# A change to a kernel

A Trainium2 kernel in raw Bass. Each change is traced through the code before it is run; then its result is given, and at the end why.

## The inputs

From the reference program:

~~~python
kernel_name = 'mk_decoder_postln_d1_seqx_r8_9a57c4'
~~~

The reference program's inputs, by name, type and shape:

~~~text
x: float32 [2, 256, 512]
ctx_4096: float32 [2, 512, 512]
L0_attn_ln_w: float32 [512]
L0_attn_ln_b: float32 [512]
L0_attn_Wq: float32 [512, 512]
L0_attn_Wk: float32 [128, 512]
L0_attn_Wv: float32 [128, 512]
L0_attn_Wo: float32 [512, 512]
L0_xattn_x1_scale: float32 [1]
L0_xattn_x1_zp: float32 [1]
L0_xattn_x2_scale: float32 [1]
L0_xattn_x2_zp: float32 [1]
L0_ffn_gate_qweight: int32 [64, 1376]
L0_ffn_gate_scales: float32 [4, 1376]
L0_ffn_gate_qzeros: int32 [4, 172]
L0_ffn_gate_g_idx: int32 [512]
L0_ffn_up_qweight: int32 [64, 1376]
L0_ffn_up_scales: float32 [4, 1376]
L0_ffn_up_qzeros: int32 [4, 172]
L0_ffn_up_g_idx: int32 [512]
L0_ffn_down_qweight: int32 [172, 512]
L0_ffn_down_scales: float32 [10, 512]
L0_ffn_down_qzeros: int32 [10, 64]
L0_ffn_down_g_idx: int32 [1376]
~~~

## The kernel

This version passes the check below. Parts that the changes do not touch are left out, as marked.

~~~python
from contextlib import ExitStack
import concourse.bass as bass
from concourse import mybir
F32, BF16, FP16, I32 = mybir.dt.float32, mybir.dt.bfloat16, mybir.dt.float16, mybir.dt.int32
ALU, ACT, AX = mybir.AluOpType, mybir.ActivationFunctionType, mybir.AxisListType
P = 128
B, S, D = 2, 256, 512
TILES = B * S // P
TPB = S // P
DC = D // P
HEADS, KV, DH = 32, 8, 16
REP = HEADS // KV
QKC = (HEADS + KV) * DH // P
WQ, WK, WV = 0, HEADS * DH, (HEADS + KV) * DH
WALL = (HEADS + 2 * KV) * DH
HALF = P // 2
QKW = P + HALF
SET = 8
SETS = HEADS // SET
PAIRS = SET // 2
KROWS = 4 * DH + 2
INTER = 1376
FC = -(-INTER // P)
GU, GD = D // P, INTER // P
MAGIC = 12582912.0
QB = 127.0
LN_EPS = 1e-5
ACT_MIN = 1e-5
PIECES = [(0, 512), (512, 512), (1024, INTER - 1024)]
def fwidth(j):
    return min(P, INTER - j * P)
def down_rows(j):
    if j < 8:
        return j, 8
    if j < 10:
        return 1024 + (j - 8), 2
    return 1280, 1
def gather_units():
    return [("gu", (m, c, p)) for p in range(len(PIECES)) for m in (1, 0) for c in range(DC)] + \
           [("down", j) for j in range(FC)]
def post_steps(b):
    return [(k, b) for k in ("attn_max", "attn_round", "attn_T", "attn_proj", "attn_ln", "ln_round", "ln_T",
                             "ctx_mm", "ctx_ln", "x2_T")]
SLOTS = B * SETS * PAIRS
MAX_LEAD = 8
SPLIT_END_AT = 4
CTX_REST_AT = 12
GU_SLOTS = 16
POST_FIRST, POST_END = 2, 8
DOWN_FIRST = 4
FFN_FIRST, FFN_EARLY = 8, 8
FILL = (1, 1, 0, 2, 1, 1, 1, 1, 1, 2)
DOWN_EARLY = 1
DOWN_CUTS = [(0, 4), (4, 8), (8, FC)]
def spread(steps, first, last):
    return [(first + n * (last - first) // len(steps), step) for n, step in enumerate(steps)]
def make_plan():
    ctx = [("ctx_op", (b, part, k)) for b in range(B) for part in range(2) for k in range(4)]
    plan = [("const", 0), ("wsum", 0), ("ln1_stats", 0), ("ln1", 0), ("xqT", 0), ("xqT", 1), ("ln1_stats", 1),
            ("wscale", 0), ("ln1", 1)] + ctx[:3] + [("xqT", 2)] + ctx[3:4] + [("xqT", 3)] + ctx[4:10] + \
           [("weights", 0), ("rowscale", 0), ("rowscale", 1), ("indices", 0)]
    ctx = ctx[10:]
    between = [("v", t) for t in range(TILES)] + [("onehots", n) for n in range(3)]
    for b in range(B):
        for c in (QKC - 1, *range(QKC - 1)):
            plan += [("qk", (b, c))] + between[:1]
            between = between[1:]
            if (b, c) in ((1, QKC - 4), (1, QKC - 3), (1, QKC - 2)):
                plan += [("scale_power", c - (QKC - 4))] + ctx[:1]
                ctx = ctx[1:]
    plan += [("qk_end", 0)]
    plan += [("split", 0)] + ctx[:2] + [("ints", 0)]
    ctx = ctx[2:]
    maxima = [("max", (s, q, pair)) for s in range(B * SETS) for q in range(TPB) for pair in range(PAIRS)]
    def max_steps(first, last):
        out = []
        for kind, (s, q, pair) in maxima[first:last]:
            out.append((kind, (s, q, pair)))
            if (q, pair) == (0, 0) and s >= 1:
                out.append(("maxT", s - 1))
            if pair == PAIRS - 1:
                out.append(("max_end", (s, q)))
        if first < len(maxima) <= last:
            out.append(("maxT", B * SETS - 1))
        return out
    extra = {z: [] for z in range(SLOTS + 1)}
    gather = gather_units()
    gu, down = gather[:6 * 4], gather[6 * 4:]
    half = SLOTS // B
    for z, step in spread(gu, 0, GU_SLOTS) + spread(post_steps(0), half + POST_FIRST, half + POST_END) + \
            spread(down, max(GU_SLOTS, half + DOWN_FIRST), SLOTS):
        extra[z].append(step)
    ffn = [("ffn", (0, j)) for j in range(FC)]
    for z, step in spread(ffn[:FFN_EARLY], half + FFN_FIRST, SLOTS):
        extra[z].append(step)
    ffn = ffn[FFN_EARLY:]
    lead = max_steps(0, 2 * MAX_LEAD)
    for n, step in enumerate(lead):
        plan += [step]
        if n == SPLIT_END_AT:
            plan += [("split_end", 0)]
        elif n == CTX_REST_AT:
            plan += ctx
    for z in range(SLOTS):
        ms = max_steps(2 * (z + MAX_LEAD), 2 * (z + MAX_LEAD) + 2)
        st, e, values = [("st", (z // 2, z % 2))], [x for x in extra[z] if x[0] != "ffn"], []
        if z % 2 == 0 and z >= 2:
            values += [("pv", z // 2 - 1)]
# ... lines 109 to 119 left out
    fill = ffn[:]
    for u in range(TPB):
        fill += [("down_mm", (0, u, c)) for c in range(3)] + [("down_out", (0, u))]
    for n, step in enumerate(post):
        plan += [step] + fill[:FILL[n]]
        fill = fill[FILL[n]:]
# ... lines 126 to 133 left out
    for step in plan:
        if step[0] in ("gu", "down"):
            out += late + [("pre", step)]
            late = [step]
        elif step[0] in ("max", "norm", "attn_max", "attn_proj", "ctx_mm"):
            out += [step] + late
            late = []
        elif step[0] in ("st", "ffn", "down_mm"):
# ... lines 142 to 146 left out
def decoder_layer(nc, x, ctx, wT, woT, ln_w, ln_b, qscal, gidx, sc_all, zq_all, qg, qu, qd, cst, shifts, out):
    plan = make_plan()
    with ExitStack() as stack:
        def sb(name, shape, dt):
            return stack.enter_context(nc.sbuf_tensor(name, shape, dt))
        def sem(name):
            return stack.enter_context(nc.semaphore(name))
# ... lines 154 to 157 left out
        region_a = sb("region_a", [P, FC * 2 * S], F32)
        w_raw = region_a[:, 0:DC * WALL].rearrange("p (c n) -> p c n", c=DC)
# ... lines 160 to 168 left out
                           for n in range(2))
        wo_q = sb("wo_q", [P, DC, D], BF16)
        qk_stack = sb("qk_stack", [P, B, HEADS + KV, S], FP16)
        w_f32 = region_a[:, FC * 2 * S - 2 * D - 128:FC * 2 * S - 128].rearrange("p (a n) -> p a n", a=2)
        w_down = [region_a[:, FC * S + j * D:FC * S + (j + 1) * D] for j in range(DOWN_EARLY)] + \
                 [qk_stack[:, :, :, :].rearrange("p b h t -> p (b h t)")[:, 2 * j * D:2 * (j + 1) * D].bitcast(F32)
                  for j in range(FC - DOWN_EARLY)]
        probs = sb("probs", [P, 2, PAIRS * 2 * S], F32)
# ... lines 177 to 213 left out
        row_s = sb("row_s", [P, TILES, 4], F32)
# ... lines 215 to 221 left out
        ones = probs_flat[:, 2 * D - P:2 * D]
        diag = probs_flat[:, 0:TILES * P].rearrange("p (u t) -> p u t", u=TILES)
        w_abs = probs_flat[:, DC * D:2 * DC * D].rearrange("p (c n) -> p c n", c=DC)
        def w_halves(m, c, piece):
            n0, nn = PIECES[piece]
            both = w_gu[:, m, c, n0:n0 + nn].bitcast(FP16)
            return both[:, 0:nn], both[:, nn:2 * nn]
        def tmp16(u):
            return tmp[:, u, 0, 0:D // 2].bitcast(BF16)
# ... lines 231 to 234 left out
        inv_n = small[:, 4:8]
        wsum = small[:, 8:12]
        wmean = small[:, 12:16]
        wscale = small[:, 16:20]
# ... lines 239 to 248 left out
        st_bank = stack.enter_context(nc.psum_tensor("st_bank", [P, 4, 512], F32))
        dve_bank = [stack.enter_context(nc.psum_tensor(f"dve_bank{i}", [P, 512], F32)) for i in range(2)]
        pv_bank = stack.enter_context(nc.psum_tensor("pv_bank", [P, 512], F32))
        act_bank = stack.enter_context(nc.psum_tensor("act_bank", [P, 512], F32))
        in_x, in_w, in_wo = [sem(f"in_x{b}") for b in range(B)], sem("in_w"), sem("in_wo")
# ... lines 254 to 256 left out
        dve_step = sem("dve_step")
        pool_step = sem("pool_step")
        pair_full, pair_free = sem("pair_full"), [sem(f"pair_free{a}") for a in range(2)]
        bank_full, bank_free = sem("bank_full"), sem("bank_free")
        abank_full, abank_done = sem("abank_full"), sem("abank_done")
        wsum_ready, wscale_ready, w_scaled = sem("wsum_ready"), sem("wscale_ready"), sem("w_scaled")
        w_ready = sem("w_ready")
        const_ready = sem("const_ready")
        var_ready, rstd_ready = sem("var_ready"), sem("rstd_ready")
        norm_ready, scaled_ready = sem("norm_ready"), sem("scaled_ready")
        diag_ready, vscale_ready = sem("diag_ready"), sem("vscale_ready")
        rowq_ready = sem("rowq_ready")
        halves_ready = sem("halves_ready")
        scratch_ready = [[sem(f"scratch_ready{b}_{g}") for g in range(3)] for b in range(B)]
# ... lines 271 to 290 left out
        scratch = nc.dram_tensor("qk_scratch", [B, QKC, 2, P, S], FP16, kind="Internal").ap()
        units = gather_units()
        qk_steps = [i for kind, i in plan if kind == "qk"]
        st_items, n = {}, 0
        for kind, i in plan:
# ... lines 296 to 299 left out
        for kind, i in plan:
            if kind == "ffn":
                ffn_items[i] = n
            if kind in ("wscale", "rowscale", "qk", "ctx_sum", "max", "norm", "ffn") or \
                    (kind == "scale_power" and i >= 1) or (kind == "down_mm" and i[0] > 0 and i[2] == 0):
                n += 1
            if kind in ("attn_proj", "ctx_mm"):
                n += TPB
        def wait_taken(eng, item):
            eng.wait_ge(pair_free[item % 2], item // 2 + 1)
        def wait_exp(eng, n, part):
            wait_taken(eng, st_items["st", (n, part)])
        block = stack.enter_context(nc.Block())
        taken = {}
        n = 0
        for kind, i in plan:
# ... lines 316 to 319 left out
        def unit_size(unit):
            kind, i = unit
            return (P, PIECES[i[2]][1]) if kind == "gu" else (fwidth(i), D)
        class Ring:
            def __init__(self, slots):
                self.n, self.slots = 0, slots
            def fill(self, eng, free):
                if self.n >= self.slots:
                    eng.wait_ge(free, self.n - self.slots + 1)
                self.n += 1
                return (self.n - 1) % self.slots
            def take(self, eng, full):
                self.n += 1
                eng.wait_ge(full, self.n)
                return (self.n - 1) % self.slots
        class Pairs:
            def __init__(self):
                self.n = 0
            def fill(self, pe):
                if self.n >= 2:
                    pe.wait_ge(pair_free[self.n % 2], self.n // 2)
                self.n += 1
                return (self.n - 1) % 2
            def take(self, eng=None):
                self.n += 1
                if eng is not None:
                    eng.wait_ge(pair_full, self.n)
                return (self.n - 1) % 2
        @block.sync
        def _(sp):
            xt = x.rearrange("b (u p) d -> p (b u) d", p=P)
            sp.dma_start(state[:, 0:TPB, :], xt[:, 0:TPB, :]).then_inc(in_x[0], 16)
            sp.dma_start(gb[:, 0, :], ln_w.partition_broadcast(P)).then_inc(in_gb, 16)
            sp.dma_start(gb[:, 1, :], ln_b.partition_broadcast(P)).then_inc(in_gb, 16)
            sp.dma_start(ident[:, :], cst[:, 0:P]).then_inc(in_cst, 16)
            sp.dma_start(w_raw, wT).then_inc(in_w, 16)
            sp.dma_start(state[:, TPB:, :], xt[:, TPB:, :]).then_inc(in_x[1], 16)
            sp.dma_start(wo_raw, woT).then_inc(in_wo, 16)
            sp.dma_start(scal[:, :], qscal).then_inc(in_s, 16)
# ... lines 359 to 364 left out
            for kind, i in plan:
                if kind == "qk":
# ... lines 367 to 381 left out
                    if c == QKC - 2:
                        sp.wait_ge(scratch_ready[b][2], 16 * (QKC - 2))
                        for r, dst in rows:
                            sp.dma_start(dst[:, SET:HEADS, :].rearrange("d (c j) t -> d c (j t)", j=SET),
                                         scratch[b, 1:QKC - 1, r // 2].rearrange("c (d j) t -> d c (j t)", d=DH)).then_inc(stack_ready[b][1], 16)
                if kind == "weights":
                    for b in range(B):
                        sp.dma_start(ctx_raw[:, b, :, :], ctx[:, b, :, :]).then_inc(in_ctx[b], 16)
                if kind == "rowscale" and i == B - 1:
                    sp.wait_ge(w_ready, 2)
                    sp.dma_start(s_f32[0:96, :], sc_all).then_inc(in_sc, 16)
                    sp.dma_start(packed[0], qg).then_inc(in_q, 16)
                    sp.dma_start(packed[1], qu).then_inc(in_q, 16)
                    sp.dma_start(packed_down[:, :, :], qd).then_inc(in_qd, 16)
                if kind == "maxT":
                    s = i
                    sp.wait_ge(abank_done, taken["maxT", s, s])
                    b, h0 = s // SETS, SET * (s % SETS)
                    for a in range(2):
# ... lines 401 to 410 left out
        def _(pe):
            ring, aring, pairs = Ring(2), Ring(1), Pairs()
            rows = [0]
            def transpose_rows(k, t=None):
                if t is None:
                    rows[0] += 1
                    pe.wait_ge(rowq_ready, rows[0])
                else:
                    pe.wait_ge(x1_cast, t + 1)
                aring.fill(pe, abank_done)
                dst = act_bank[:, 0:D // 2].bitcast(BF16)
                src = tmp16(k)
                for c in range(DC):
                    last = pe.transpose(dst[:, c * P:(c + 1) * P], src[:, c * P:(c + 1) * P], ident16[:, :])
                last.then_inc(abank_full, 1)
            for kind, i in plan:
                if kind == "wscale":
                    pe.wait_ge(wsum_ready, 4)
                    k = ring.fill(pe, bank_free)
                    pe.matmul(dve_bank[k][:, 0:4], ones[:, :], wsum, start=True, stop=True).then_inc(bank_full, 1)
                if kind == "xqT":
                    if i == 0:
                        pe.wait_ge(const_ready, 1)
                    transpose_rows(i % TPB)
                if kind == "rowscale":
                    b = i
                    pe.wait_ge(diag_ready, b + 1)
                    k = ring.fill(pe, bank_free)
                    for u in range(TPB):
                        last = pe.matmul(dve_bank[k][:, u * P:(u + 1) * P], ones[:, :], diag[:, TPB * b + u, :], start=True, stop=True)
                    last.then_inc(bank_full, 1)
                if kind == "qk":
                    b, c = i
# ... lines 444 to 538 left out
                if kind == "pv":
                    n = i
                    s, kc = n // TPB, n % TPB
                    b, g0 = s // SETS, (SET * (s % SETS)) // REP
                    if n == 0:
                        pe.wait_ge(abank_done, taken["v", TILES - 1, TILES - 1])
                    if kc == 0 and s >= 1:
                        pe.wait_ge(oT_ready, s)
                    wait_exp(pe, n, 0)
# ... lines 548 to 638 left out
        def _(act):
            aring, pairs = Ring(1), Pairs()
            rows_scaled = [0]
            def scale_rows(src):
                for u in range(TPB):
                    rows_scaled[0] += 1
                    act.wait_ge(norm_ready, rows_scaled[0])
                    act.activation(tmp[:, u, 1, :], src(u), ACT.Copy, scale=amax[:, u, 2:3]).then_inc(scaled_ready, 1)
            def evacuate_rows(t):
                aring.take(act, abank_full)
                act.activation(rowT[:, :, t * P:(t + 1) * P],
                               act_bank[:, 0:D // 2].bitcast(BF16).rearrange("p (c t) -> p c t", c=DC),
                               ACT.Copy).then_inc(abank_done, 1)
            def cast(n):
                kk, nn = unit_size(units[n])
                act.wait_ge(unpacked, n + 1)
                if n >= 2:
                    wait_taken(act, st_items[units[n - 2]])
                act.activation(nib16[0:kk, n % 2, 0:nn], nibbles[0:kk, n % 2, 0:nn], ACT.Copy).then_inc(nib_ready, 1)
            for j in range(SET):
                act.dma_start(trig[j::SET, :, :].rearrange("d a t -> d (a t)"), cst[0:DH, P:P + 2 * S]).then_inc(in_trig, 16)
            for kind, i in plan:
                if kind == "wsum":
                    act.wait_ge(in_w, 16)
                    for n, (a, e) in enumerate(((WQ, WK), (WK, WV), (WV, WALL))):
                        act.activation(w_abs[:, :, 0:e - a], w_raw[:, :, a:e], ACT.Abs,
                                       accum_out=wsum[:, n:n + 1]).then_inc(wsum_ready, 1)
                        act.wait_ge(wsum_ready, n + 1)
                    act.wait_ge(in_wo, 16)
                    act.activation(w_abs[:, :, :], wo_raw, ACT.Abs, accum_out=wsum[:, 3:4]).then_inc(wsum_ready, 1)
                if kind == "wscale":
                    act.wait_ge(wscale_ready, 1)
                    turned = w_turn.rearrange("p (k c d j) -> p k c j d", k=DC, c=QKC, j=SET)
                    raw = w_raw[:, :, 0:WV].rearrange("p k (c j d) -> p k c j d", c=QKC, j=SET)
                    for kc in range(DC):
                        act.activation(turned[:, kc, 0:QKC - 1, :, :], raw[:, kc, 0:QKC - 1, :, :], ACT.Copy, scale=wscale[:, 0:1])
                    act.activation(turned[:, :, QKC - 1, :, :], raw[:, :, QKC - 1, :, :], ACT.Copy, scale=wscale[:, 1:2])
                    act.activation(w_raw[:, :, WV:WALL], w_raw[:, :, WV:WALL], ACT.Copy, scale=wscale[:, 2:3]).then_inc(w_scaled, 1)
                    act.activation(wo_raw, wo_raw, ACT.Copy, scale=wscale[:, 3:4]).then_inc(w_scaled, 1)
                if kind == "xqT":
                    evacuate_rows(i)
                if kind == "qk":
# ... lines 681 to 684 left out
                if kind == "v":
                    aring.take(act, abank_full)
                    act.wait_ge(vscale_ready, i // TPB + 1)
                    act.wait_ge(v_cleared, 1)
                    act.activation(v_rows[:, i, :, 0:DH], act_bank[:, 0:P].rearrange("p (g d) -> p g d", g=KV),
                                   ACT.Copy, scale=row_s[:, i, 1:2]).then_inc(abank_done, 1)
                if kind == "ctx_op":
                    b, part, k = i
                    raw, quantised = (m[:, b, 2 * part:2 * part + 2, :] for m in (ctx_raw, ctx_q))
                    if k == 0:
                        act.wait_ge(in_ctx[b], 16)
                        act.wait_ge(const_ready, 2)
                    else:
                        act.wait_ge(ctx_step, 3 * (2 * b + part) + k)
                    if k == 0:
# ... lines 700 to 794 left out
        def _(pool):
            n = 0
            steps = [0]
            def done(ins):
                steps[0] += 1
                ins.then_inc(pool_step, 1)
                pool.wait_ge(pool_step, steps[0])
            done(pool.memset(v_rows[:, :, :, :], 0.0))
            pool.memset(v_rows[:, :, :, DH:DH + 1], 1.0).then_inc(v_cleared, 1)
            pool.wait_ge(v_cleared, 1)
            pool.memset(qk_stack[4 * DH:KROWS, :, HEADS:, :], -1.0).then_inc(rows_cleared, 1)
            pool.wait_ge(rows_cleared, 1)
            pool.wait_ge(const_ready, 1)
            for kind, i in plan:
                if kind in ("ln1_stats", "attn_proj", "ctx_mm", "down_out"):
                    for t in [TPB * i[0] + i[1]] if kind == "down_out" else range(TPB * i, TPB * i + TPB):
                        n += 1
                        pool.wait_ge(var_ready, n)
                        pool.tensor_tensor(rstd[:, t:t + 1], mv[:, t, 2:3], half_neg, ALU.pow).then_inc(rstd_ready, 1)
                        pool.wait_ge(rstd_ready, n)
                if kind == "pre" and units.index(i) >= 1 and units[units.index(i) - 1][0] == "gu":
                    k = units.index(i) - 1
                    high, low = w_halves(*units[k][1])
                    pool.wait_ge(high_w, k + 1)
                    pool.tensor_tensor(low, w_f32[:, k % 2, 0:unit_size(units[k])[1]], high, ALU.subtract).then_inc(low_w, 1)
                    pool.wait_ge(low_w, k + 1)
                if kind == "indices":
                    pool.wait_ge(in_s, 80)
                    f = gixf
                    done(pool.tensor_copy(f[:, 0, :], gix[:, :]))
                    gu_cols, d_cols = slice(0, 2 * DC), slice(2 * DC, 19)
                    for cols, g in ((gu_cols, GU), (d_cols, GD)):
                        done(pool.tensor_scalar(f[:, 1, cols], f[:, 0, cols], 0.0, float(g), ALU.is_lt, ALU.mult))
                    done(pool.tensor_tensor(f[:, 2, :], f[:, 0, :], f[:, 1, :], ALU.add))
                    for cols, g in ((gu_cols, GU), (d_cols, GD)):
                        done(pool.tensor_scalar(f[:, 0, cols], f[:, 2, cols], 0.0, float(g - 1), ALU.max, ALU.min))
                    for k in range(19):
                        done(pool.tensor_scalar(onehotT[:, k, :], rowcode[:, 0 if k < DC else 1 if k < 2 * DC else 2, :],
                                                f[:, 0, k:k + 1], None, ALU.is_equal))
                    pool.sem_inc(onehotT_ready, 1)
                    done(pool.memset(s_rows[96:P, :].bitcast(F32), 0.0))
                    done(pool.memset(z_rows[0:96, :].bitcast(F32), 0.0))
                if kind == "split":
                    pool.wait_ge(s_split, 2)
                    pool.tensor_tensor(s_rest[0:96, :], s_f32[0:96, :], s_part[0:96, :], ALU.subtract).then_inc(s_rest_ready, 1)
                    pool.wait_ge(s_rest_ready, 1)
                if kind == "ints":
                    pool.wait_ge(z_ints_ready, 1)
                    z = z_int[96:P, :, :]
                    for dst, src in ((z_rows[96:P, 0:1024].rearrange("p (v i) -> p v i", v=8), z[:, :, 0:128]),
                                     (z_rows[96:P, 1024:1280].rearrange("p (c i r) -> p r c i", c=2, r=4),
                                      z[:, :, 128:160].rearrange("p (r c) i -> p r c i", c=2)),
                                     (z_rows[96:P, 1280:INTER].rearrange("p (i v) -> p v i", v=8), z[:, :, 160:172])):
                        done(pool.tensor_scalar(dst, src, -1.0, -1.0, ALU.mult, ALU.add))
                    pool.sem_inc(z_ready, 1)
                if kind == "split_end":
                    pool.wait_ge(s_split, 4)
                    pool.tensor_tensor(s_rows[64:96, :], s_rest[64:96, :], s_part[64:96, :], ALU.subtract).then_inc(srows_ready, 1)
                    pool.wait_ge(srows_ready, 1)
        @block.vector
        def _(dve):
            ring = Ring(2)
            steps, lns, scaled = [0], [0], [0]
            def link(*instructions):
                for ins in instructions:
                    steps[0] += 1
                    ins.then_inc(dve_step, 1)
                dve.wait_ge(dve_step, steps[0])
            def statistics(tiles):
                link(*[dve.bn_stats(stats[:, t, 0:6], state[:, t, :]) for t in tiles])
                link(*[dve.bn_aggr(mv[:, t, 0:2], stats[:, t, 0:6]) for t in tiles])
                for t in tiles:
                    dve.tensor_scalar(mv[:, t, 2:3], mv[:, t, 1:2], LN_EPS, None, ALU.add).then_inc(var_ready, 1)
                lns[0] += len(tiles)
            def normalise(tiles):
                dve.wait_ge(rstd_ready, lns[0])
                link(*[dve.tensor_scalar(state[:, t, :], state[:, t, :], mv[:, t, 0:1], rstd[:, t:t + 1],
                                         ALU.subtract, ALU.mult) for t in tiles])
            def unpack(n):
                kind, i = units[n]
                kk, nn = unit_size(units[n])
                if kind == "gu":
                    m, c, piece = i
                    n0 = PIECES[piece][0]
                    src, amount = packed[m][:, n0:n0 + nn], shift[:, c:c + 1]
                else:
                    part = 0 if i < 8 else 1 if i < 10 else 2
                    if i == 0:
                        dve.wait_ge(in_qd, 16)
                    src, amount = packed_down[0:kk, part, :], shift[0:kk, DC + i:DC + i + 1]
                dve.tensor_scalar(nibbles[0:kk, n % 2, 0:nn], src, amount, 15, ALU.logical_shift_right,
                                  ALU.bitwise_and).then_inc(unpacked, 1)
            def quantise_rows(tiles, src):
                link(*[dve.tensor_reduce(amax[:, u, 0:1], src(u), AX.X, ALU.max, apply_absolute_value=True) for u in range(TPB)])
                link(*[dve.tensor_scalar(row_s[:, t, 0:1], amax[:, u, 0:1], ACT_MIN, 1.0 / QB, ALU.max, ALU.mult)
                       for u, t in enumerate(tiles)])
            for kind, i in plan:
                if kind == "const":
                    link(dve.memset(magic, MAGIC), dve.memset(half_neg, -0.5), dve.memset(top, MAGIC + 255.0),
                         dve.memset(unmagic, -(MAGIC + 128.0)), dve.memset(mid, 127.0),
                         dve.memset(ones[:, :], 1.0), dve.memset(ones16[:, :], 1.0),
                         dve.memset(inv_n[:, 0:1], 1.0 / (HEADS * DH * D)), dve.memset(inv_n[:, 1:3], 1.0 / (KV * DH * D)),
                         dve.memset(inv_n[:, 3:4], 1.0 / (D * D)))
                    dve.wait_ge(in_cst, 16)
                    link(dve.tensor_copy(ident16[:, :], ident[:, :]), dve.tensor_copy(identh[:, :], ident[:, :]))
                    dve.sem_inc(const_ready, 1)
                if kind == "wscale":
                    k = ring.take(dve, bank_full)
                    link(dve.tensor_tensor(wmean, dve_bank[k][:, 0:4], inv_n, ALU.mult))
                    dve.tensor_scalar(wmean, wmean, 1e-5, None, ALU.max).then_inc(bank_free, 1)
                    dve.wait_ge(bank_free, 1)
                    dve.reciprocal(wscale, wmean).then_inc(wscale_ready, 1)
                    link(dve.tensor_scalar(k_fold, wmean[:, 1:2], float(DH) ** -0.5, None, ALU.mult))
                    dve.wait_ge(in_s, 80)
                    link(dve.reciprocal(inv_s[:, 0:1], scal[:, 0:1]), dve.reciprocal(inv_s[:, 1:2], scal[:, 2:3]),
                         dve.tensor_scalar(off1, scal[:, 1:2], -1.0, 128.0, ALU.mult, ALU.add),
                         dve.tensor_scalar(off2, scal[:, 3:4], -1.0, 128.0, ALU.mult, ALU.add),
                         dve.tensor_tensor(ss, scal[:, 0:1], scal[:, 2:3], ALU.mult))
                    link(dve.tensor_tensor(ss_off1, ss, off1, ALU.mult), dve.tensor_tensor(ss_off2, ss, off2, ALU.mult))
                    dve.scalar_tensor_tensor(out=ss_off12, in0=ss_off1, scalar=float(D), in1=off2,
                                             op0=ALU.mult, op1=ALU.mult).then_inc(const_ready, 1)
                if kind == "weights":
                    for b in range(B):
                        link(*[dve.tensor_tensor(row_s[:, t, 1:2], row_s[:, t, 0:1], wmean[:, 2:3], ALU.mult)
                               for t in range(TPB * b, TPB * b + TPB)])
                        dve.sem_inc(vscale_ready, 1)
                    dve.wait_ge(w_scaled, 1)
                    qk, raw_v = w_qk[:, :, 0:P], w_raw[:, :, WV:WALL]
                    link(dve.tensor_scalar(qk, w_turn.rearrange("p (k n) -> p k n", n=P), MAGIC, MAGIC, ALU.add, ALU.subtract),
                         dve.tensor_scalar(w_v, raw_v, MAGIC, MAGIC, ALU.add, ALU.subtract))
                    link(dve.tensor_scalar(qk, qk, 1.0, -1.0, ALU.min, ALU.max), dve.tensor_scalar(w_v, w_v, 1.0, -1.0, ALU.min, ALU.max))
                    link(dve.tensor_copy(w_qk[:, :, P:QKW], w_qk[:, :, 0:HALF]))
                    dve.sem_inc(w_ready, 1)
                    dve.wait_ge(w_scaled, 2)
                    link(dve.tensor_scalar(wo_q[:, :, :], wo_raw, MAGIC, MAGIC, ALU.add, ALU.subtract))
                    dve.tensor_scalar(wo_q[:, :, :], wo_q[:, :, :], 1.0, -1.0, ALU.min, ALU.max).then_inc(w_ready, 1)
                if kind == "ln1_stats":
                    dve.wait_ge(in_x[i], 16)
                    statistics(range(TPB * i, TPB * i + TPB))
                if kind == "ln1":
                    b = i
                    tiles = range(TPB * b, TPB * b + TPB)
                    dve.wait_ge(in_gb, 32)
                    if b >= 1:
                        dve.wait_ge(abank_done, taken["xqT", TPB * b - 1, TPB * b - 1])
                    link(*[dve.scalar_tensor_tensor(out=tmp[:, u, 1, :], in0=state[:, t, :], scalar=mv[:, t, 0:1],
                                                    in1=gb[:, 0, :], op0=ALU.subtract, op1=ALU.mult)
                           for u, t in enumerate(tiles)])
                    dve.wait_ge(rstd_ready, lns[0])
                    link(*[dve.scalar_tensor_tensor(out=tmp[:, u, 0, :], in0=tmp[:, u, 1, :], scalar=rstd[:, t:t + 1],
                                                    in1=gb[:, 1, :], op0=ALU.mult, op1=ALU.add) for u, t in enumerate(tiles)])
                    quantise_rows(tiles, lambda u: tmp[:, u, 0, :])
                    for u, t in enumerate(tiles):
                        link(dve.reciprocal(amax[:, u, 2:3], row_s[:, t, 0:1]))
                    link(*[dve.tensor_scalar(tmp[:, u, 1, :], tmp[:, u, 0, :], amax[:, u, 2:3], None, ALU.mult) for u in range(TPB)])
                    for u in range(TPB):
                        dve.tensor_scalar(tmp16(u), tmp[:, u, 1, :], MAGIC, MAGIC, ALU.add, ALU.subtract).then_inc(rowq_ready, 1)
                    link(*[dve.tensor_scalar(diag[:, t, :], ident[:, :], row_s[:, t, 0:1], None, ALU.mult)
                           for u, t in enumerate(tiles)])
                    dve.sem_inc(diag_ready, 1)
                if kind == "rowscale":
                    b = i
                    k = ring.take(dve, bank_full)
                    dve.wait_ge(in_trig, 16 * SET)
                    link(dve.tensor_tensor(trig_s[:, b, 0, :], trig[:, 0, :], dve_bank[k][:, 0:S], ALU.mult),
                         dve.tensor_tensor(trig_s[:, b, 1, :], trig[:, 1, :], dve_bank[k][:, 0:S], ALU.mult))
                    dve.sem_inc(bank_free, 1)
                if kind in ("qk", "qk_end"):
                    n = qk_steps.index(i) if kind == "qk" else len(qk_steps)
                    if kind == "qk":
                        b, c = i
                        k = ring.take(dve, bank_full)
                        fold = k_fold if c == QKC - 1 else wmean[:, 0:1]
                        rot = tmp[:, n % 2, 0, :]
                        dve.scalar_tensor_tensor(out=rot, in0=dve_bank[k][:, :], scalar=fold,
                                                 in1=trig_s[:, b, :, :].rearrange("p a t -> p (a t)"),
                                                 op0=ALU.mult, op1=ALU.mult).then_inc(bank_free, 1)
                    if n >= 1:
                        b, c = qk_steps[n - 1]
                        dve.wait_ge(high_ready, n)
                        dve.tensor_tensor(qk_halves[b][:, c, 1, :], tmp[:, (n - 1) % 2, 1, 0:S], qk_halves[b][:, c, 0, :],
                                          ALU.subtract).then_inc(halves_ready, 1)
                    if kind == "qk":
                        dve.wait_ge(bank_free, ring.n)
                        if n >= 2:
                            dve.wait_ge(halves_ready, n - 1)
                        dve.tensor_tensor(tmp[:, n % 2, 1, 0:S], rot[:, 0:S], rot[:, S:2 * S], ALU.add).then_inc(turned_ready, 1)
                if kind == "scale_power" and i == 0:
# ... lines 983 to 1002 left out
                if kind == "ctx_sum":
# ... lines 1004 to 1006 left out
                    k = ring.take(dve, bank_full)
                    dve.tensor_scalar(corr[:, b, :], dve_bank[k][:, :], ss_off1, ss_off12, ALU.mult, ALU.add).then_inc(bank_free, 1)
                if kind == "ints":
                    dve.wait_ge(in_sc, 32)
# ... lines 1011 to 1013 left out
                if kind == "split_end":
                    dve.wait_ge(in_q, 32)
                    unpack(0)
                    unpack(1)
                    for b in range(B):
                        for g, count in enumerate((1, 1, QKC - 2)):
                            dve.wait_ge(scratch_ready[b][g], 16 * count)
                    dve.wait_ge(abank_done, taken["onehots", 2, 2])
                if kind == "max":
                    s, q, pair = i
                    k = ring.take(dve, bank_full)
                    dve.tensor_reduce(mrow[:, q, 0, 2 * pair:2 * pair + 2],
                                      dve_bank[k][:, :].rearrange("p (e k) -> p e k", e=2), AX.X, ALU.max).then_inc(bank_free, 1)
                if kind == "max_end":
                    s, q = i
# ... lines 1029 to 1143 left out
def kernel(**inputs):
# ... lines 1145 to 1148 left out
    def pack(m):
        return np.ascontiguousarray(m.reshape(-1, P, m.shape[1]).transpose(1, 0, 2))
# ... lines 1151 to 1206 left out
    args = [nc.dram_tensor(n, v.shape, mybir.dt.from_np(v.dtype), kind="ExternalInput").ap() for n, v in arrays.items()]
    out = nc.dram_tensor("out", (B, S, D), F32, kind="ExternalOutput").ap()
# ... lines 1209 to 1212 left out
~~~

## The check

Each version is built for the chip and then run in the instruction-level simulator with its race detector on. The run must end, and the outputs must be finite and agree with the reference within bounds. A version can fail by a data race, a semaphore race, a deadlock, NaN or inf, wrong values, a read of memory that it has not written, or a refusal by the build. The simulator fills memory that was never written with NaN and refuses most reads of bytes that still belong to an earlier tile. The race detector takes semaphore waits and drains, with what follows from them, as order. Queue order serves between TensorE's matmuls and transposes, except in the row-tile case below; on another engine it does not order a compute instruction's write after an earlier compute instruction's read, whatever the distance. It also counts as data races, when nothing orders them, two engines on one PSUM bank and 32-partition quadrant, reads included; two matmuls from different row tiles of one tiling mode into one bank and quadrant; and two Pool instructions in which different Q7 cores both read or both write the same 16 partitions, the cores being counted from each operand's start partition. A wait on an engine's compute instruction covers its earlier compute instructions. Most reads of SBUF or PSUM bytes last written under another tensor's name are refused, padding included.

## Change 1, to the kernel above

~~~diff
--- before.py
+++ after.py
@@ -56,18 +56,18 @@
     return [(first + n * (last - first) // len(steps), step) for n, step in enumerate(steps)]
 def make_plan():
     ctx = [("ctx_op", (b, part, k)) for b in range(B) for part in range(2) for k in range(4)]
-    plan = [("const", 0), ("wsum", 0), ("ln1_stats", 0), ("ln1", 0), ("xqT", 0), ("xqT", 1), ("ln1_stats", 1),
-            ("wscale", 0), ("ln1", 1)] + ctx[:3] + [("xqT", 2)] + ctx[3:4] + [("xqT", 3)] + ctx[4:10] + \
-           [("weights", 0), ("rowscale", 0), ("rowscale", 1), ("indices", 0)]
-    ctx = ctx[10:]
-    between = [("v", t) for t in range(TILES)] + [("onehots", n) for n in range(3)]
-    for b in range(B):
-        for c in (QKC - 1, *range(QKC - 1)):
-            plan += [("qk", (b, c))] + between[:1]
-            between = between[1:]
-            if (b, c) in ((1, QKC - 4), (1, QKC - 3), (1, QKC - 2)):
-                plan += [("scale_power", c - (QKC - 4))] + ctx[:1]
-                ctx = ctx[1:]
+    plan = [("const", 0), ("ln1_stats", 0), ("idents", 0), ("wsum", 0), ("ln1", 0), ("wscale", 0), ("ln1_q", 0), ("xqT", 0), ("xqT", 1),
+            ("rowscale", 0), ("ln1_stats", 1), ("weights", 0), ("indices", 0), ("qk", (0, QKC - 1)), ("wo_sum", 0), ("qk", (0, 0)),
+            ("wo_scale", 0), ("v", 0), ("scalars", 0), ("qk", (0, 1)), ("v", 1), ("wo", 0), ("qk", (0, 2)), ("qk", (0, 3)),
+            ("ln1", 1), ("ln1_q", 1), ("xqT", 2), ("xqT", 3), ("rowscale", 1)] + ctx[:2]
+    ctx = ctx[2:]
+    between = [("v", 2), ("v", 3)] + [("onehots", n) for n in range(3)]
+    for c in (QKC - 1, *range(QKC - 1)):
+        plan += [("qk", (1, c))] + between[:1]
+        between = between[1:]
+        if 1 <= c <= 3:
+            plan += [("scale_power", c - 1)] + ctx[:1]
+            ctx = ctx[1:]
     plan += [("qk_end", 0)]
     plan += [("split", 0)] + ctx[:2] + [("ints", 0)]
     ctx = ctx[2:]
@@ -300,7 +300,7 @@
         for kind, i in plan:
             if kind == "ffn":
                 ffn_items[i] = n
-            if kind in ("wscale", "rowscale", "qk", "ctx_sum", "max", "norm", "ffn") or \
+            if kind in ("wscale", "wo_scale", "rowscale", "qk", "ctx_sum", "max", "norm", "ffn") or \
                     (kind == "scale_power" and i >= 1) or (kind == "down_mm" and i[0] > 0 and i[2] == 0):
                 n += 1
             if kind in ("attn_proj", "ctx_mm"):
@@ -349,10 +349,10 @@
         def _(sp):
             xt = x.rearrange("b (u p) d -> p (b u) d", p=P)
             sp.dma_start(state[:, 0:TPB, :], xt[:, 0:TPB, :]).then_inc(in_x[0], 16)
+            sp.dma_start(w_raw, wT).then_inc(in_w, 16)
             sp.dma_start(gb[:, 0, :], ln_w.partition_broadcast(P)).then_inc(in_gb, 16)
             sp.dma_start(gb[:, 1, :], ln_b.partition_broadcast(P)).then_inc(in_gb, 16)
             sp.dma_start(ident[:, :], cst[:, 0:P]).then_inc(in_cst, 16)
-            sp.dma_start(w_raw, wT).then_inc(in_w, 16)
             sp.dma_start(state[:, TPB:, :], xt[:, TPB:, :]).then_inc(in_x[1], 16)
             sp.dma_start(wo_raw, woT).then_inc(in_wo, 16)
             sp.dma_start(scal[:, :], qscal).then_inc(in_s, 16)
@@ -387,7 +387,7 @@
                 if kind == "weights":
                     for b in range(B):
                         sp.dma_start(ctx_raw[:, b, :, :], ctx[:, b, :, :]).then_inc(in_ctx[b], 16)
-                if kind == "rowscale" and i == B - 1:
+                if kind == "wo":
                     sp.wait_ge(w_ready, 2)
                     sp.dma_start(s_f32[0:96, :], sc_all).then_inc(in_sc, 16)
                     sp.dma_start(packed[0], qg).then_inc(in_q, 16)
@@ -425,12 +425,16 @@
                 last.then_inc(abank_full, 1)
             for kind, i in plan:
                 if kind == "wscale":
+                    pe.wait_ge(wsum_ready, 3)
+                    k = ring.fill(pe, bank_free)
+                    pe.matmul(dve_bank[k][:, 0:3], ones[:, :], wsum[:, 0:3], start=True, stop=True).then_inc(bank_full, 1)
+                if kind == "wo_scale":
                     pe.wait_ge(wsum_ready, 4)
                     k = ring.fill(pe, bank_free)
-                    pe.matmul(dve_bank[k][:, 0:4], ones[:, :], wsum, start=True, stop=True).then_inc(bank_full, 1)
+                    pe.matmul(dve_bank[k][:, 0:1], ones[:, :], wsum[:, 3:4], start=True, stop=True).then_inc(bank_full, 1)
                 if kind == "xqT":
                     if i == 0:
-                        pe.wait_ge(const_ready, 1)
+                        pe.wait_ge(const_ready, 2)
                     transpose_rows(i % TPB)
                 if kind == "rowscale":
                     b = i
@@ -664,6 +668,7 @@
                         act.activation(w_abs[:, :, 0:e - a], w_raw[:, :, a:e], ACT.Abs,
                                        accum_out=wsum[:, n:n + 1]).then_inc(wsum_ready, 1)
                         act.wait_ge(wsum_ready, n + 1)
+                if kind == "wo_sum":
                     act.wait_ge(in_wo, 16)
                     act.activation(w_abs[:, :, :], wo_raw, ACT.Abs, accum_out=wsum[:, 3:4]).then_inc(wsum_ready, 1)
                 if kind == "wscale":
@@ -674,6 +679,8 @@
                         act.activation(turned[:, kc, 0:QKC - 1, :, :], raw[:, kc, 0:QKC - 1, :, :], ACT.Copy, scale=wscale[:, 0:1])
                     act.activation(turned[:, :, QKC - 1, :, :], raw[:, :, QKC - 1, :, :], ACT.Copy, scale=wscale[:, 1:2])
                     act.activation(w_raw[:, :, WV:WALL], w_raw[:, :, WV:WALL], ACT.Copy, scale=wscale[:, 2:3]).then_inc(w_scaled, 1)
+                if kind == "wo_scale":
+                    act.wait_ge(wscale_ready, 2)
                     act.activation(wo_raw, wo_raw, ACT.Copy, scale=wscale[:, 3:4]).then_inc(w_scaled, 1)
                 if kind == "xqT":
                     evacuate_rows(i)
@@ -693,7 +700,7 @@
                     raw, quantised = (m[:, b, 2 * part:2 * part + 2, :] for m in (ctx_raw, ctx_q))
                     if k == 0:
                         act.wait_ge(in_ctx[b], 16)
-                        act.wait_ge(const_ready, 2)
+                        act.wait_ge(const_ready, 3)
                     else:
                         act.wait_ge(ctx_step, 3 * (2 * b + part) + k)
                     if k == 0:
@@ -888,6 +895,12 @@
                 link(*[dve.tensor_reduce(amax[:, u, 0:1], src(u), AX.X, ALU.max, apply_absolute_value=True) for u in range(TPB)])
                 link(*[dve.tensor_scalar(row_s[:, t, 0:1], amax[:, u, 0:1], ACT_MIN, 1.0 / QB, ALU.max, ALU.mult)
                        for u, t in enumerate(tiles)])
+            def mean_scale(a, e):
+                k = ring.take(dve, bank_full)
+                dve.tensor_tensor(wmean[:, a:e], dve_bank[k][:, 0:e - a], inv_n[:, a:e], ALU.mult).then_inc(bank_free, 1)
+                dve.wait_ge(bank_free, ring.n)
+                link(dve.tensor_scalar(wmean[:, a:e], wmean[:, a:e], 1e-5, None, ALU.max))
+                dve.reciprocal(wscale[:, a:e], wmean[:, a:e]).then_inc(wscale_ready, 1)
             for kind, i in plan:
                 if kind == "const":
                     link(dve.memset(magic, MAGIC), dve.memset(half_neg, -0.5), dve.memset(top, MAGIC + 255.0),
@@ -895,16 +908,17 @@
                          dve.memset(ones[:, :], 1.0), dve.memset(ones16[:, :], 1.0),
                          dve.memset(inv_n[:, 0:1], 1.0 / (HEADS * DH * D)), dve.memset(inv_n[:, 1:3], 1.0 / (KV * DH * D)),
                          dve.memset(inv_n[:, 3:4], 1.0 / (D * D)))
+                    dve.sem_inc(const_ready, 1)
+                if kind == "idents":
                     dve.wait_ge(in_cst, 16)
                     link(dve.tensor_copy(ident16[:, :], ident[:, :]), dve.tensor_copy(identh[:, :], ident[:, :]))
                     dve.sem_inc(const_ready, 1)
                 if kind == "wscale":
-                    k = ring.take(dve, bank_full)
-                    link(dve.tensor_tensor(wmean, dve_bank[k][:, 0:4], inv_n, ALU.mult))
-                    dve.tensor_scalar(wmean, wmean, 1e-5, None, ALU.max).then_inc(bank_free, 1)
-                    dve.wait_ge(bank_free, 1)
-                    dve.reciprocal(wscale, wmean).then_inc(wscale_ready, 1)
+                    mean_scale(0, 3)
                     link(dve.tensor_scalar(k_fold, wmean[:, 1:2], float(DH) ** -0.5, None, ALU.mult))
+                if kind == "wo_scale":
+                    mean_scale(3, 4)
+                if kind == "scalars":
                     dve.wait_ge(in_s, 80)
                     link(dve.reciprocal(inv_s[:, 0:1], scal[:, 0:1]), dve.reciprocal(inv_s[:, 1:2], scal[:, 2:3]),
                          dve.tensor_scalar(off1, scal[:, 1:2], -1.0, 128.0, ALU.mult, ALU.add),
@@ -914,10 +928,6 @@
                     dve.scalar_tensor_tensor(out=ss_off12, in0=ss_off1, scalar=float(D), in1=off2,
                                              op0=ALU.mult, op1=ALU.mult).then_inc(const_ready, 1)
                 if kind == "weights":
-                    for b in range(B):
-                        link(*[dve.tensor_tensor(row_s[:, t, 1:2], row_s[:, t, 0:1], wmean[:, 2:3], ALU.mult)
-                               for t in range(TPB * b, TPB * b + TPB)])
-                        dve.sem_inc(vscale_ready, 1)
                     dve.wait_ge(w_scaled, 1)
                     qk, raw_v = w_qk[:, :, 0:P], w_raw[:, :, WV:WALL]
                     link(dve.tensor_scalar(qk, w_turn.rearrange("p (k n) -> p k n", n=P), MAGIC, MAGIC, ALU.add, ALU.subtract),
@@ -925,6 +935,7 @@
                     link(dve.tensor_scalar(qk, qk, 1.0, -1.0, ALU.min, ALU.max), dve.tensor_scalar(w_v, w_v, 1.0, -1.0, ALU.min, ALU.max))
                     link(dve.tensor_copy(w_qk[:, :, P:QKW], w_qk[:, :, 0:HALF]))
                     dve.sem_inc(w_ready, 1)
+                if kind == "wo":
                     dve.wait_ge(w_scaled, 2)
                     link(dve.tensor_scalar(wo_q[:, :, :], wo_raw, MAGIC, MAGIC, ALU.add, ALU.subtract))
                     dve.tensor_scalar(wo_q[:, :, :], wo_q[:, :, :], 1.0, -1.0, ALU.min, ALU.max).then_inc(w_ready, 1)
@@ -946,6 +957,8 @@
                     quantise_rows(tiles, lambda u: tmp[:, u, 0, :])
                     for u, t in enumerate(tiles):
                         link(dve.reciprocal(amax[:, u, 2:3], row_s[:, t, 0:1]))
+                if kind == "ln1_q":
+                    tiles = range(TPB * i, TPB * i + TPB)
                     link(*[dve.tensor_scalar(tmp[:, u, 1, :], tmp[:, u, 0, :], amax[:, u, 2:3], None, ALU.mult) for u in range(TPB)])
                     for u in range(TPB):
                         dve.tensor_scalar(tmp16(u), tmp[:, u, 1, :], MAGIC, MAGIC, ALU.add, ALU.subtract).then_inc(rowq_ready, 1)
@@ -954,6 +967,9 @@
                     dve.sem_inc(diag_ready, 1)
                 if kind == "rowscale":
                     b = i
+                    link(*[dve.tensor_tensor(row_s[:, t, 1:2], row_s[:, t, 0:1], wmean[:, 2:3], ALU.mult)
+                           for t in range(TPB * b, TPB * b + TPB)])
+                    dve.sem_inc(vscale_ready, 1)
                     k = ring.take(dve, bank_full)
                     dve.wait_ge(in_trig, 16 * SET)
                     link(dve.tensor_tensor(trig_s[:, b, 0, :], trig[:, 0, :], dve_bank[k][:, 0:S], ALU.mult),
~~~

### Trace

1. The diff, hunk by hunk.
- make_plan: new order. `idents`, `ln1_q`, `wo_sum`, `wo_scale`, `scalars` and `wo` become steps. All five batch-0 `qk` steps now stand before `("ln1", 1)`.
- Item counter: adds `wo_scale`.
- sync: `w_raw` is loaded earlier. The scale and packed loads move to step `wo`.
- PE: the `wsum` matmul splits into 3 columns and 1 column of `dve_bank`, and the `xqT` wait becomes `const_ready` 2.
- ACT: `wo_sum` and the `wo_raw` scaling become separate, with `wscale_ready` 2. `ctx_op` waits `const_ready` 3.
- DVE: `mean_scale` on `wmean`, `wscale`, `bank_free`. `idents`, `scalars`, `wo` and `ln1_q` are split off. `row_s[..1:2]` and `vscale_ready` move to `rowscale`.

2. Do the split matmuls keep their semaphores in step? `wsum_ready` reaches 3 in `wsum` and 4 in `wo_sum`. PE fills the ring in the order wscale, rowscale 0, qk(0,4), qk(0,0), wo_scale. These are fills 1, 2, 3, 4, 5, in slots 0, 1, 0, 1, 0. DVE takes them in the same order.
`mean_scale(0, 3)` takes with ring.n = 1, increments `bank_free` to 1 and waits for 1. `mean_scale(3, 4)` has ring.n = 5. `bank_free` then stands at 1 + 1 (rowscale) + 2 (qk) + 1 = 5, so `dve.wait_ge(bank_free, ring.n)` is met. Operand widths agree: `dve_bank[k][:, 0:3]` with `inv_n[:, 0:3]`, and `0:1` with `inv_n[:, 3:4]`. The `max` result is linked before `reciprocal`. This closes.

3. Do the constants still precede their readers? `const_ready` is 1 after the memsets, 2 after `idents`, 3 after `scalars`. The wscale matmul reads `ones`. Its chain is wsum and then bank fill 1, and it has no wait on `const_ready` of its own, since the `xqT` wait comes later.
Before the change the wscale matmul followed `xqT` 0 on PE, whose `pe.wait_ge(const_ready, 1)` covered `ones`. Now `wscale` precedes `xqT`, and the printed PE lines before it are `pe.wait_ge(wsum_ready, 3)` and the ring fill. `wsum_ready` comes from ACT, whose printed wait is `act.wait_ge(in_w, 16)`, with nothing from DVE. The `memset` of `ones` on DVE is therefore not ordered before PE's read of `ones` in any printed line. This is a data race between DVE's write and PE's read of `probs_flat[:, 896:1024]`. In time the `w_raw` load most likely outlasts the memset, but for this pair the detector takes only semaphore waits and drains, with what follows from them, as order, not time.

4. Does `w_abs` overlap `ones` or `diag`? `w_abs` is `probs_flat` 2048 to 4096, `ones` is 896 to 1024, and `diag` is 0 to 512. They are disjoint. ACT's `wo_sum` rewrites `w_abs` after `act.wait_ge(wsum_ready, n + 1)` with n = 2, which covers the earlier write.

5. `tmp` is shared between `ln1` and `qk`. QKC = 40 * 16 / 128 = 5. The `qk` order is n = 0: (0,4), n = 1: (0,0), n = 2: (0,1), n = 3: (0,2), n = 4: (0,3), then n = 5: (1,4).
First trip, n = 0: `rot` is `tmp[:, 0, 0, :]`, and the sum goes to `tmp[:, 0, 1, 0:S]`. PE's transposes from `tmp16(0)` precede this qk's matmul on PE, and `ring.take(dve, bank_full)` waits for that matmul. `rot` may therefore overwrite the rows.
Middle trip, n = 2: DVE waits `high_ready` 2, subtracts from `tmp[:, 1, 1, 0:S]` for step 1, waits `halves_ready` 1, and writes `tmp[:, 0, 1, 0:S]`.
Trip n = 4: it waits `high_ready` 4 and finishes the low half of step 3. It then writes the sum of step 4 into `tmp[:, 0, 1, 0:S]` with `turned_ready` 5. The low half of step 4 is left to trip 5.

6. What runs between trips 4 and 5? The plan has `("ln1", 1), ("ln1_q", 1), ("xqT", 2), ("xqT", 3), ("rowscale", 1)` and two ctx operations. `ln1` for b = 1 begins with
`dve.wait_ge(in_gb, 32)` and `dve.wait_ge(abank_done, taken["xqT", TPB * b - 1, TPB * b - 1])`.
Both were met long before. It then writes `out=tmp[:, u, 1, :]` for u = 0 and 1. With u = 0 this covers `tmp[:, 0, 1, 0:S]`, which holds the sum of (0,3).

7. Who still needs those bytes? In trip 5 DVE executes `tmp[:, (n - 1) % 2, 1, 0:S]` minus `qk_halves[b][:, c, 0, :]` with n = 5, reading `tmp[:, 0, 1, 0:S]`. By then `ln1_q` has put `tmp[:, 0, 0, :] * amax` there. The low half of (0,3) becomes a normalised activation minus the high half, instead of a small rounding remainder. That is wrong on every schedule.

8. Is the high half safe? Its producer lies in left-out lines (ACT's qk branch, lines 681 to 684, is among them). It increments `high_ready` and must take the sum, as the `turned_ready` and `high_ready` handshake shows. The first wait for `high_ready` 5 is in trip 5, after `ln1`. The write in `ln1` is therefore not ordered after the other engine's read of step 4's sum. The write also has no wait on `turned_ready` 5, so DVE's own previous write is not known to be complete either. For VectorE the Trainium skill says of the DRAIN only that it does not make a same-engine read-after-write safe.

9. Could another wait order it? `link` counts `dve_step` on DVE alone. `rstd_ready` belongs to `ln1_stats` 1, far earlier. `v` 1 and `wo` are earlier steps than qk(0,3). No printed wait between trip 4 and `ln1` mentions the high half.

10. Remaining places. `ln1` writing `tmp[:, u, 0, :]` comes after a link on the first group, which covers the rot read. `rowscale` 0 reads `wmean[:, 2:3]`, linked in `wscale`. ACT's `v` waits `vscale_ready` 1, given in rowscale 0, and `row_s[:, 2:4]` comes with rowscale 1 before `v` 2. `w_ready` 2 is reached in DVE's `wo`, whose `w_scaled` 2 comes from ACT's `wo_scale`, earlier in the plan. No cycle appears.

11. Weighing. The new place of `ln1` 1 tears apart the one-step delay of the qk pipeline. The overwrite of `tmp[:, 0, 1, 0:S]` is unordered with the reader that makes the high half. The wscale read of `ones` has also lost its wait. Both are order faults that the detector should meet before any output is compared. The wrong low half of (0,3) would spoil values only at the end. A data race is forecast first, with wrong values as the fallback.

Verdict before the run: it fails with a data race (chance of passing: 3 in 100).

### Result

The version failed with a data race.

~~~text
RaceCondition: Single-core race (core 0)
READ(probs) without proper synchronization with prior op WRITE(probs) which is DVE instruction #6, but this READ is only synchronized with DVE instructions through #0.
Prior Instruction I-2601 : DVE Memset out=[dt.float32@probs_set+896:[[4096, 128], [1, 128]]] mode=Const constant=1065353216  update:S[dve_step]++1
Current Instruction I-158 :  PE Matmult wait:S[wsum_ready]>=3 out=[dt.float32@dve_bank0_set:[[512, 128], [1, 3]]] in=[dt.float32@small_set+8:[[64, 128], [1, 3]], dt.float32@probs_set+896:[[4096, 128], [1, 128]]] start_tensor_calc=True stop_tensor_calc=True tile_size=(128, 128) tile_position=(0, 0)  update:S[bank_full]++1
~~~

## Trying a fix

Step 3 found it: I-158 is the `wscale` matmul, waiting only for `wsum_ready` 3; DVE #6 is the `ones` memset at 896. The wait for `const_ready` 1 belongs there. Steps 6 to 8 found the second fault: the pending low half must finish before `("ln1", 1)`.

~~~diff
--- before.py
+++ after.py
@@ -60,5 +60,5 @@
             ("rowscale", 0), ("ln1_stats", 1), ("weights", 0), ("indices", 0), ("qk", (0, QKC - 1)), ("wo_sum", 0), ("qk", (0, 0)),
             ("wo_scale", 0), ("v", 0), ("scalars", 0), ("qk", (0, 1)), ("v", 1), ("wo", 0), ("qk", (0, 2)), ("qk", (0, 3)),
-            ("ln1", 1), ("ln1_q", 1), ("xqT", 2), ("xqT", 3), ("rowscale", 1)] + ctx[:2]
+            ("qk_low", QKC), ("ln1", 1), ("ln1_q", 1), ("xqT", 2), ("xqT", 3), ("rowscale", 1)] + ctx[:2]
     ctx = ctx[2:]
     between = [("v", 2), ("v", 3)] + [("onehots", n) for n in range(3)]
@@ -426,4 +426,5 @@
             for kind, i in plan:
                 if kind == "wscale":
+                    pe.wait_ge(const_ready, 1)
                     pe.wait_ge(wsum_ready, 3)
                     k = ring.fill(pe, bank_free)
@@ -976,6 +977,6 @@
                          dve.tensor_tensor(trig_s[:, b, 1, :], trig[:, 1, :], dve_bank[k][:, 0:S], ALU.mult))
                     dve.sem_inc(bank_free, 1)
-                if kind in ("qk", "qk_end"):
-                    n = qk_steps.index(i) if kind == "qk" else len(qk_steps)
+                if kind in ("qk", "qk_low", "qk_end"):
+                    n = qk_steps.index(i) if kind == "qk" else i if kind == "qk_low" else len(qk_steps)
                     if kind == "qk":
                         b, c = i
@@ -986,9 +987,11 @@
                                                  in1=trig_s[:, b, :, :].rearrange("p a t -> p (a t)"),
                                                  op0=ALU.mult, op1=ALU.mult).then_inc(bank_free, 1)
-                    if n >= 1:
+                    if n >= 1 and i != qk_steps[QKC]:
                         b, c = qk_steps[n - 1]
                         dve.wait_ge(high_ready, n)
                         dve.tensor_tensor(qk_halves[b][:, c, 1, :], tmp[:, (n - 1) % 2, 1, 0:S], qk_halves[b][:, c, 0, :],
                                           ALU.subtract).then_inc(halves_ready, 1)
+                    if kind == "qk_low":
+                        dve.wait_ge(halves_ready, n)
                     if kind == "qk":
                         dve.wait_ge(bank_free, ring.n)
~~~

`const_ready` 1 follows the linked memsets. `qk_low` waits for `high_ready` 5, subtracts, and waits for `halves_ready` 5, so `ln1` overwrites `tmp` only after its readers; step (1, 4) skips the subtraction, keeping ten increments. ACT likely makes each high half in its own qk step, so no deadlock is expected. Left-out waits, or buffers that share bytes with the now later `wo_raw` or `w_abs` work, are the main risk. Chance of passing: 66 in 100.

The patched version passed the check.

The run confirms that the patched version builds, ends, is free of races to the detector and agrees with the reference; it was not run on a chip. The patch cures both faults. It gives up the one-step delay at the batch boundary: DVE waits there for the high and low halves of (0, 3). The added wait and `qk_low` ran together, so neither is proven alone. That ACT makes each high half in its own step was a guess at left-out lines.

## Why change 1 failed

The deciding rule comes from the message: a read needs a synchronised prior write. The Trainium skill's architecture page agrees that engines order only through semaphores. In the passing kernel `("xqT", 0)` preceded `("wscale", 0)` on PE, so its wait covered `ones`.

For `tmp` the rule is that bytes left for a later trip may be overwritten only after their last reader. Before the change, both `ln1` steps preceded every `qk` step.

On a chip the memsets start without any wait, while `wsum` needs the weight load and three ACT passes. This pair would likely come out right by time, but nothing guarantees it (not run).

The trace in hindsight. The forecast was right. Step 3 decided it, with the right pair, columns and lost wait. Step 8 holds false words: "says of the DRAIN only that it does not make a same-engine read-after-write safe". The skill also calls it a pipeline flush and a start-to-start gap, and says that it is not a data-visibility fence. Its claim about the high half's reader rests on left-out lines.

The second fault, steps 6 to 9, was never reported by a run: the first race ended the failing run, and the patched version mends both together. The early overwrite by `ln1` follows from printed lines alone, but no run shows which message it would have drawn.

To carry over. When steps of a shared plan are reordered, list for each engine the waits in the steps that used to run before the moved step, and check that every operand of the step that now runs earlier, constants included, is still ordered after its write, by a wait of its own or by what follows from other waits. A value that one loop trip leaves for the next needs the same check when other work is put between them.
